# A change to a kernel

A Trainium2 kernel in Tile for eight cores. Each change is traced through the code before it is run; then its result is given, and at the end why.

## The inputs

From the reference program:

~~~python
kernel_name = 'mk_xattn_ffn_d1_seqx_r8_af38a8'
~~~

The reference program's inputs, by name, type and shape, before any split over the cores:

~~~text
x: bfloat16 [16, 256, 128]
ctx_1024: bfloat16 [16, 1601, 128]
L0_xattn_q_w: bfloat16 [128, 128]
L0_xattn_q_b: bfloat16 [128]
L0_xattn_k_w: bfloat16 [128, 128]
L0_xattn_k_b: bfloat16 [128]
L0_xattn_v_w: bfloat16 [128, 128]
L0_xattn_v_b: bfloat16 [128]
L0_xattn_o_w: bfloat16 [128, 128]
L0_xattn_o_b: bfloat16 [128]
L0_ffn_router_w: bfloat16 [8, 128]
L0_ffn_w1: bfloat16 [8, 128, 512]
L0_ffn_w2: bfloat16 [8, 512, 128]
~~~

## The kernel

This version passes the check below.

~~~python
import ml_dtypes
import numpy as np
from concourse import bass, mybir
from concourse.libnrt import CoreAddress, get_dma_mask_from_physical, logical_to_physical_core_id
F32 = mybir.dt.float32
BF = mybir.dt.bfloat16
I32 = mybir.dt.int32
AF = mybir.ActivationFunctionType
ALU = mybir.AluOpType
AX = mybir.AxisListType
ET = mybir.EngineType
NEG = -30000.0
SCALE = 8.0 ** -0.5
CAP = 1281.0
SAFE = 160.0
BIG = 3.0e38
def input_shard_spec():
    ax = ("core_a", "core_b", "hbm")
    return {"x": (ax, None, None), "ctx_1024": (ax, None, None)}
def _pack(cols):
    off, parts, n = {}, [], 0
    for k, a in cols.items():
        off[k] = (n, a.shape[1])
        n += a.shape[1]
        parts.append(a)
    return np.concatenate(parts, 1).astype(ml_dtypes.bfloat16), off
def _consts():
    p = np.arange(128)
    A, B = {}, {}
    pos = np.arange(256, dtype=np.float32)
    freq = 1.0 / 10000.0 ** (np.arange(4, dtype=np.float32) / 4)
    ang = pos[None, :] * freq[(p % 4)][:, None]
    sign = np.where(p % 8 < 4, -1.0, 1.0)[:, None]
    A["cos"] = np.cos(ang)
    A["sin"] = np.sin(ang) * sign
    A["hm"] = np.repeat((np.arange(4)[None, :] == ((p // 8) % 4)[:, None]).astype(float), 64, axis=1)
    A["hb"] = (np.arange(16)[None, :] == (p // 8)[:, None]).astype(float)
    m = np.zeros((128, 2, 2, 128))
    j = np.arange(128)
    for v in range(2):
        for hf in range(2):
            i = (32 * hf + p % 32)[:, None]
            ok = ((j < 64) & (j >= i) & (v == 0)) | ((j >= 64) & (j - 64 <= i))
            m[:, v, hf] = np.where(ok, 0.0, NEG)
    B["mask"] = m.reshape(128, 512)
    B["irep"] = (np.arange(32)[None, :] == (p % 32)[:, None]).astype(float)
    B["triu"] = (p[:, None] < p[None, :]).astype(float)
    B["ones"] = np.ones((128, 128))
    e = np.zeros((4, 32))
    for hh in range(4):
        e[hh, 8 * hh : 8 * hh + 8] = 1.0
    B["eo"] = np.broadcast_to(e.reshape(1, 128), (128, 128))
    mq = np.zeros((128, 2, 128))
    i = (p % 64)[:, None]
    for v in range(2):
        ok = ((j < 64) & (j >= i) & (v == 0)) | ((j >= 64) & (j - 64 <= i))
        mq[:, v] = np.where(ok, 0.0, NEG)
    B["irq"] = (np.arange(64)[None, :] == (p % 64)[:, None]).astype(float)
    B["mq"] = mq.reshape(128, 256)
    return _pack(A), _pack(B)
def kernel(tc, ins, outs):
    nc = tc.nc
    x, ctx = ins["x"], ins["ctx_1024"]
    out = outs[0]
    (caA, offA), (caB, offB) = _consts()
    tabA = nc.inline_tensor(caA, name="tabA")
    tabB = nc.inline_tensor(caB, name="tabB")
    rmask = np.zeros((8, 64), np.float32)
    for r in range(8):
        for q in range(8):
            rmask[r, q * 8 : q * 8 + 8] = 1.0 if q < r else 0.0
    rtab = nc.inline_tensor(rmask, name="rtab")
    groups = [list(range(8))]
    with (
        tc.sbuf_pool(name="sb", bufs=1) as sb,
        tc.psum_pool(name="pbig", bufs=1) as pbig,
        tc.psum_pool(name="psm", bufs=2) as psm,
        tc.manual_schedule(engines={ET.PE, ET.Activation, ET.DVE, ET.Pool}),
    ):
        V, P_, T = nc.vector, nc.gpsimd, nc.tensor
        nc.scalar.preload_act_table_set("natural_log_exp_and_others")
        xt = sb.tile([128, 2, 2, 128], BF, name="xt")
        ct = sb.tile([128, 2, 2, 128], BF, name="ct")
        cA = sb.tile([128, caA.shape[1]], BF, name="cA")
        cB = sb.tile([128, caB.shape[1]], BF, name="cB")
        wn = sb.tile([128, 4, 128], BF, name="wn")
        rwn = sb.tile([8, 128], BF, name="rwn")
        w1 = sb.tile([128, 8, 512], BF, name="w1")
        w2 = sb.tile([128, 8, 4, 128], BF, name="w2")
        rm = sb.tile([1, 8, 8], F32, name="rm")
        brow = sb.tile([128, 2, 2, 128], BF, name="brow")
        bv = sb.tile([128, 128], BF, name="bv")
        bo = sb.tile([128, 128], BF, name="bo")
        def C(k):
            if k in offA:
                a, n = offA[k]
                return cA[:, a : a + n]
            a, n = offB[k]
            return cB[:, a : a + n]
        def big(tag, shape, name):
            return pbig.tile(shape, F32, name=name, tag=tag)
        def sm(shape, name, dt=F32):
            return psm.tile(shape, dt, name=name, tag="sm")
        nc.sync.dma_start(out=xt[:], in_=x.rearrange("b (p j) d -> p b j d", j=2))
        nc.scalar.dma_start(out=ct[:], in_=ctx[:, 0:256, :].rearrange("b (p j) d -> p b j d", j=2))
        nc.sync.dma_start(out=wn[:, 1, :], in_=ins["L0_xattn_k_w"][:, :])
        nc.scalar.dma_start(out=wn[:, 0, :], in_=ins["L0_xattn_q_w"][:, :])
        nc.sync.dma_start(out=cA[:], in_=tabA[:, :])
        nc.sync.dma_start(out=wn[:, 2, :], in_=ins["L0_xattn_v_w"][:, :])
        nc.sync.dma_start(out=cB[:], in_=tabB[:, :])
        nc.sync.dma_start(out=wn[:, 3, :], in_=ins["L0_xattn_o_w"][:, :])
        w1d, w2d = ins["L0_ffn_w1"], ins["L0_ffn_w2"]
        for q in range(2):
            nc.sync.dma_start(out=w1[:, 4 * q : 4 * q + 4, :], in_=w1d[4 * q : 4 * q + 4].rearrange("e h f -> h e f"))
        for q in range(2):
            nc.sync.dma_start(
                out=w2[:, 4 * q : 4 * q + 4], in_=w2d[4 * q : 4 * q + 4].rearrange("e (p c) h -> p e c h", c=4)
            )
        pid = nc.sync.partition_id()
        nc.sync.dma_start(out=rm[:].rearrange("o a b -> o (a b)"), in_=rtab[bass.ds(pid, 1), :])
        idp = sb.tile([128, 256], BF, name="idp")
        ident = idp[:, 0:128]
        wz = sb.tile([128, 512], BF, name="wz")
        vx = sb.tile([128, 2, 4, 4, 160], BF, name="vx")
        ctxT = sb.tile([128, 2, 320], BF, name="ctxT")
        kT = sb.tile([128, 2, 320], BF, name="kT")
        epsc = sb.tile([128, 1], F32, name="epsc")
        alls = sb.tile([128, 8, 2, 256], BF, name="alls")
        lgp = sb.tile([128, 4, 16], F32, name="lgp")
        rep = sb.tile([128, 4, 8], F32, name="rep")
        onef = sb.tile([1, 128], F32, name="onef")
        onr = sb.tile([128, 256], BF, name="onr")
        mhalf = sb.tile([128, 2], F32, name="mhalf")
        ebase = sb.tile([128, 1], F32, name="ebase")
        U32 = mybir.dt.uint32
        V.memset(wz[:].bitcast(U32), 0)
        V.memset(brow[:].rearrange("o i v d -> o (i v d)").bitcast(U32), 0)
        V.memset(idp[:].bitcast(U32), 0)
        P_.memset(bv[:].bitcast(U32), 0)
        P_.memset(bo[:].bitcast(U32), 0)
        def row_load(k, dst):
            P_.dma_start(out=dst, in_=ins[f"L0_xattn_{k}_b"].rearrange("(o d) -> o d", o=1))
        row_load("k", brow[0:1, 1, 0, :])
        row_load("q", brow[0:1, 0, 0, :])
        P_.affine_select(
            out=ident, in_=ident, compare_op=ALU.not_equal, fill=1.0, base=0, pattern=[[-1, 128]], channel_multiplier=1
        )
        P_.affine_select(
            out=idp[:, 128:256].rearrange("p (a h e) -> p a h e", h=2, e=4),
            in_=idp[:, 128:256].rearrange("p (a h e) -> p a h e", h=2, e=4),
            compare_op=ALU.not_equal,
            fill=1.0,
            base=-4,
            pattern=[[-8, 16], [4, 2], [-1, 4]],
            channel_multiplier=1,
        )
        row_load("v", bv[0:1, :])
        row_load("o", bo[0:1, :])
        P_.dma_start(out=rwn[:], in_=ins["L0_ffn_router_w"][:, :])
        P_.memset(ebase[:], float(np.exp(SCALE)))
        P_.memset(lgp[:], BIG)
        P_.memset(rep[:], BIG)
        P_.memset(onef[:], 1.0)
        P_.memset(mhalf[:], -0.5)
        V.memset(epsc[:], 1e-5)
        V.memset(onr[:], 1.0)
        V.memset(ctxT[:, :, 0:64], 0.0)
        V.memset(kT[:, :, 0:64], 0.0)
        vz = vx[:, 0].rearrange("p b c d -> p (b c d)").bitcast(U32)
        V.memset(vz[:, 0:768], 0)
        nc.scalar.copy(
            vz[:, 768:1280].rearrange("p (a c) -> p a c", c=256),
            wz[:].bitcast(U32).unsqueeze(1).to_broadcast([128, 2, 256]),
        )
        wT = sb.tile([128, 2, 256], BF, name="wT")
        wvo = sb.tile([128, 2, 128], BF, name="wvo")
        xnT = sb.tile([128, 2, 256], BF, name="xnT")
        xn = sb.tile([128, 4, 128], BF, name="xn")
        st = sb.tile([128, 4, 6], F32, name="st")
        mv = sb.tile([128, 4, 2], F32, name="mv")
        rs = sb.tile([128, 4], F32, name="rs")
        qr = sb.tile([128, 2, 256], BF, name="qr")
        qx = sb.tile([128, 2, 4, 4, 64], BF, name="qx")
        sq = sb.tile([128, 2, 2, 256], BF, name="sq")
        ra = sb.tile([128, 2, 2, 2, 256], BF, name="ra")
        ke = sb.tile([128, 2, 256], BF, name="ke")
        hmv = C("hm").rearrange("p (h q) -> p h q", h=4)
        csv = cA[:, 0:512].rearrange("p (v s) -> p v s", v=2)
        def warm(dst, n=1):
            for _ in range(n):
                T.matmul(dst, wz[:, 0:128], wz[:], start=True, stop=True, skip_group_check=True)
        def tiles(b):
            return (2 * b, 2 * b + 1)
        def bsl(b):
            return slice(2 * b, 2 * b + 2)
        def ctx_T(b, cp):
            pc = sm([128, 2, 128], f"pc{b}", BF)
            for j in range(2):
                T.transpose(pc[:, j, :], ct[:, b, j, :], ident)
            cp(ctxT[:, b, 64:320].rearrange("d (p j) -> d j p", j=2), pc[:])
        def ln1_bn(b):
            for i in tiles(b):
                V.bn_stats(st[:, i, :], xt[:, b, i % 2, :])
        def ln1_aggr(b):
            for i in tiles(b):
                V.bn_aggr(mv[:, i, :], st[:, i, :])
        def ln1_rs(b):
            nc.scalar.activation(rs[:, bsl(b)], mv[:, bsl(b), 1], AF.Ln, bias=epsc[:], scale=1.0)
            nc.scalar.activation(rs[:, bsl(b)], rs[:, bsl(b)], AF.Exp, scale=-0.5)
        def ln1_apply(b, eng):
            for i in tiles(b):
                eng.tensor_scalar(
                    xn[:, i, :], xt[:, b, i % 2, :], mv[:, i, 0:1], rs[:, i : i + 1], ALU.subtract, ALU.mult
                )
        def x_T(b, cp):
            px = sm([128, 2, 128], f"px{b}", BF)
            for j in range(2):
                T.transpose(px[:, j, :], xn[:, 2 * b + j, :], ident)
            cp(xnT[:, b, :].rearrange("d (p j) -> d j p", j=2), px[:])
        def bias_mm(pq, i):
            for v in range(2):
                T.matmul(pq[:, v, :], brow[:, i, v, :], onr[:], start=(v == 0), stop=False, skip_group_check=True)
        def proj(pq, i, rhs):
            for v in range(2):
                T.matmul(
                    pq[:, v, :],
                    wT[:, i, 128 * v : 128 * v + 128],
                    rhs,
                    start=False,
                    stop=True,
                    skip_group_check=True,
                )
        def rope(eng, src, i, b, dst, cs):
            eng.tensor_tensor(ra[:, i, b, :, cs], src[:, :, cs], csv[:, :, cs], ALU.mult)
            eng.tensor_tensor(dst, ra[:, i, b, 0, cs], ra[:, i, b, 1, cs], ALU.add)
        def expand_q(b, t0, t1):
            n = t1 - t0
            src = qr[:, b, 64 * t0 : 64 * t1].rearrange("p (t q) -> p t q", q=64)
            V.tensor_tensor(
                qx[:, b, t0:t1],
                src.unsqueeze(2).to_broadcast([128, n, 4, 64]),
                hmv.unsqueeze(1).to_broadcast([128, n, 4, 64]),
                ALU.mult,
            )
        flag = sb.tile([1, 2], I32, name="flag")
        pns, oks = {}, {}
        def squares(b):
            V.tensor_tensor(sq[:, 0, b], kT[:, b, 64:320], kT[:, b, 64:320], ALU.mult)
            V.tensor_tensor(sq[:, 1, b], qr[:, b], qr[:, b], ALU.mult)
        def check_a(b):
            pn = pns[b] = sm([128, 512], f"pn{b}")
            for i in range(2):
                for j in range(2):
                    T.matmul(
                        pn[:, 16 * (2 * i + j) : 16 * (2 * i + j) + 16],
                        sq[:, i, b, 128 * j : 128 * j + 128],
                        C("hb"),
                        start=True,
                        stop=True,
                    )
        def check_b1(b):
            mx = oks[b, 0] = sb.tile([128, 1], F32, name=f"mx{b}")
            V.tensor_reduce(mx[:], pns[b][:, 0:64], axis=AX.X, op=ALU.max)
        def check_b2(b):
            ok = oks[b] = sb.tile([128, 1], BF, name=f"ok{b}")
            V.tensor_scalar(ok[:], oks[b, 0][:], SAFE, None, ALU.is_le)
        def check_c(b):
            T.matmul(pns[b][0:1, 256:257], oks[b][:], C("ones")[:, 0:1], start=True, stop=True)
            V.tensor_copy(flag[:, b : b + 1], pns[b][0:1, 256:257])
        def v_mm(b):
            pv = sm([128, 4, 4, 4, 8], f"pv{b}")
            T.matmul(
                pv[:].rearrange("k t g h d -> k t (g h d)"),
                onr[:, 0:128],
                bv[:].unsqueeze(1).to_broadcast([128, 4, 128]),
                start=True,
                stop=False,
                skip_group_check=True,
            )
            for t in range(4):
                T.matmul(
                    pv[:, t].rearrange("k g h d -> k (g h d)"),
                    ctxT[:, b, 64 * t : 64 * t + 128],
                    wvo[:, 0, :],
                    start=False,
                    stop=True,
                    skip_group_check=True,
                )
            return pv
        def v_evac(b, pv, cp):
            cp(
                vx[:, b].rearrange("k t g x -> k (t g) x").rearrange("k a (h x) -> k a h x", x=40)[:, :, :, 0:8],
                pv[:].rearrange("k t g h d -> k (t g) h d"),
            )
        maskv = C("mask").rearrange("p (v f k) -> p v f k", v=2, f=2)
        mqv = C("mq").rearrange("p (v k) -> p v k", v=2)
        irep, irq, eo = C("irep"), C("irq"), C("eo")
        Pt, Sd = {}, {}
        def mask_mm(b, tp, gp):
            S = Sd[b, tp, gp] = big("AB"[gp], [128, 2, 2, 4, 64], f"S{b}{tp}{gp}")
            for ti in range(2):
                for half in range(2):
                    v = 1 if (tp == 0 and ti == 0) else 0
                    for gi in range(2):
                        r = slice(32 * (2 * gp + gi), 32 * (2 * gp + gi) + 32)
                        T.matmul(
                            S[:, gi, ti, :, 32 * half : 32 * half + 32],
                            maskv[r, v, half, :],
                            irep[r, :].unsqueeze(1).to_broadcast([32, 4, 32]),
                            start=(half == 0 and ti == 0),
                            stop=False,
                            skip_group_check=True,
                        )
        def kq_mm(b, tp, gp):
            S = Sd[b, tp, gp]
            for ti in range(2):
                t = 2 * tp + ti
                for gi in range(2):
                    r = slice(32 * (2 * gp + gi), 32 * (2 * gp + gi) + 32)
                    T.matmul(
                        S[:, gi, ti],
                        kT[r, b, 64 * t : 64 * t + 128],
                        qx[r, b, t],
                        start=False,
                        stop=(ti == 1),
                        skip_group_check=True,
                    )
        def exps(b, tp, gp):
            P = Pt[b, tp, gp] = sb.tile([128, 2, 2, 4, 64], BF, name=f"P{b}{tp}{gp}")
            nc.scalar.activation(P[:], Sd[b, tp, gp][:], AF.Exp, scale=SCALE)
        def scores(b, tp, gp):
            mask_mm(b, tp, gp)
            kq_mm(b, tp, gp)
            exps(b, tp, gp)
        def mask_rows(S, tp, h):
            r = slice(64 * h, 64 * h + 64)
            for t0, t1, v in ((0, 1, 1), (1, 2, 0)) if tp == 0 else ((0, 2, 0),):
                T.matmul(
                    S[:, t0:t1],
                    mqv[r, v, :],
                    irq[r, :].unsqueeze(1).to_broadcast([64, 4 * (t1 - t0), 64]),
                    start=(t0 == 0),
                    stop=False,
                    skip_group_check=True,
                )
        def true_max(b):
            Q = sm([128, 2, 4, 64], "Q")
            for tp in range(2):
                for g in range(4):
                    r = slice(32 * g, 32 * g + 32)
                    mask_rows(Q[:], tp, g % 2)
                    for ti in range(2):
                        t = 2 * tp + ti
                        T.matmul(
                            Q[:, ti],
                            kT[r, b, 64 * t : 64 * t + 128],
                            qx[r, b, t],
                            start=False,
                            stop=(ti == 1),
                            skip_group_check=True,
                        )
                    m = sb.tile([128, 512], F32, name="fm", tag="fm")
                    D = sb.tile([128, 512], F32, name="fd", tag="fd")
                    V.tensor_copy(D[:], Q[:].rearrange("k t h q -> k (t h q)"))
                    P_.partition_all_reduce(m[:], D[:], 128, bass.bass_isa.ReduceOp.max)
                    V.tensor_tensor(D[:], D[:], m[:], ALU.subtract)
                    P_.tensor_tensor(
                        Pt[b, tp, g // 2][:, g % 2].rearrange("k t h q -> k (t h q)"),
                        ebase[:].to_broadcast([128, 512]),
                        D[:],
                        ALU.pow,
                    )
        def guard(b):
            (rv,) = nc.values_load_multi_w_load_instructions(
                flag[0:1, b : b + 1], engines=[ET.PE, ET.DVE, ET.Pool], min_val=0, max_val=128
            )[1]
            with tc.If(rv < 128, preferred_fallthrough_block=False):
                true_max(b)
        cn = sb.tile([128, 2, 256], BF, name="cn")
        cds = {}
        def pv_den(b, tp):
            cd = cds[b, tp] = big(f"C{tp}", [128, 2, 128], f"cd{b}{tp}")
            for hh in range(4):
                for g in range(4):
                    T.matmul(
                        cd[32 * g : 32 * g + 32, 1, :],
                        eo[:, 32 * hh : 32 * hh + 32],
                        Pt[b, tp, g // 2][:, g % 2, :, hh, :],
                        start=(hh == 0),
                        stop=False,
                        skip_group_check=True,
                    )
            for hh in range(4):
                for ti in range(2):
                    t = 2 * tp + ti
                    for g in range(4):
                        T.matmul(
                            cd[32 * g : 32 * g + 32, 0, 64 * ti : 64 * ti + 64],
                            vx[:, b, t, g, 32 * hh : 32 * hh + 32],
                            Pt[b, tp, g // 2][:, g % 2, ti, hh, :],
                            start=False,
                            stop=(hh == 3 and ti == 1),
                            skip_group_check=True,
                        )
        def norm(b, tp):
            cd = cds[b, tp]
            ts = slice(128 * tp, 128 * tp + 128)
            rd = sb.tile([128, 128], F32, name=f"rd{b}{tp}")
            V.reciprocal(rd[:], cd[:, 1, :])
            V.tensor_tensor(cn[:, b, ts], cd[:, 0, :], rd[:], ALU.mult)
        x1 = sb.tile([128, 4, 128], F32, name="x1")
        hb = sb.tile([128, 4, 128], BF, name="hb")
        hT = sb.tile([128, 2, 256], BF, name="hT")
        acc = sb.tile([128, 4, 128], F32, name="acc")
        st2 = sb.tile([128, 4, 6], F32, name="st2")
        mv2 = sb.tile([128, 4, 2], F32, name="mv2")
        ve = sb.tile([128, 4], F32, name="ve")
        rs2 = sb.tile([128, 4], F32, name="rs2")
        r1 = sb.tile([128, 4], F32, name="r1")
        m1 = sb.tile([128, 4], F32, name="m1")
        x1T = sb.tile([128, 2, 256], F32, name="x1T")
        rwT = sb.tile([128, 8], BF, name="rwT")
        rcT = sb.tile([128, 8], F32, name="rcT")
        m8 = sb.tile([128, 4, 8], F32, name="m8")
        mr = sb.tile([128, 4, 16], F32, name="mr")
        M = sb.tile([128, 4, 8], BF, name="M")
        sh = sb.tile([128, 4], F32, name="sh")
        Gp = sb.tile([128, 4, 8], F32, name="Gp")
        def cnj(b):
            return cn[:, b, :].rearrange("d (p j) -> d j p", j=2)
        rwp = {}
        def router_a():
            prw = rwp[0] = sm([128, 8], "prw")
            T.matmul(prw[:], rwn[:], ident[0:8, 0:8], start=True, stop=False, skip_group_check=True)
            nc.scalar.mul(rwT[:], prw[:], -1.0 / 128)
        def router_b():
            T.matmul(rwp[0][:], C("ones"), rwT[:], start=False, stop=True, skip_group_check=True)
            nc.scalar.copy(rcT[:], rwp[0][:])
        pops = {}
        def x1_pre(b):
            pp = pops[b] = sm([128, 2, 2, 128], f"po{b}")
            kw = dict(stop=False, skip_group_check=True)
            T.matmul(pp[:, 0], ident, xt[:, b], start=True, **kw)
            T.matmul(
                pp[:, 0], onr[:, 0:128], bo[:].unsqueeze(1).to_broadcast([128, 2, 128]), start=False, **kw
            )
            T.matmul(pp[:, 1], bo[:], onr[:], start=False, **kw)
            for j in range(2):
                T.matmul(pp[:, 1, j], xt[:, b, j, :], ident, start=False, **kw)
        def x1_mm(b):
            pp = pops[b]
            kw = dict(start=False, stop=True, skip_group_check=True)
            for j in range(2):
                T.matmul(pp[:, 0, j], cnj(b)[:, j, :], wvo[:, 1, :], **kw)
            T.matmul(pp[:, 1], wvo[:, 1, :], cnj(b), **kw)
        def x1_evac(b, cp):
            cp(x1[:, bsl(b)], pops[b][:, 0])
        def x1T_evac(b, cp):
            cp(x1T[:, b, :].rearrange("d (j p) -> d j p", j=2), pops[b][:, 1])
        def logit_mm(b):
            pl = sm([128, 2, 8], f"pl{b}")
            for j in range(2):
                T.matmul(pl[:, j, :], x1T[:, b, 128 * j : 128 * j + 128], rcT[:], start=True, stop=True)
            return pl
        def top_cp(b, pl):
            V.tensor_copy(lgp[:, bsl(b), 0:8], pl[:])
        def top_a(b):
            for i in tiles(b):
                V.max(m8[:, i, :], lgp[:, i, 0:8])
            V.tensor_copy(rep[:, bsl(b), 0:2], m8[:, bsl(b), 0:2])
        def top_b(b):
            for i in tiles(b):
                V.match_replace(
                    out=mr[:, i, :], in_to_replace=rep[:, i, :], in_values=lgp[:, i, :], imm_value=-BIG
                )
            V.tensor_scalar(M[:, bsl(b)], mr[:, bsl(b), 0:8], -BIG, 0.5, ALU.is_equal, ALU.mult)
        def ln2_stats(b):
            for i in tiles(b):
                V.bn_stats(st2[:, i, :], pops[b][:, 0, i % 2])
            for i in tiles(b):
                V.bn_aggr(mv2[:, i, :], st2[:, i, :])
        def ln2_rs(b):
            V.tensor_scalar(ve[:, bsl(b)], mv2[:, bsl(b), 1], 1e-5, None, ALU.add)
            P_.tensor_tensor(rs2[:, bsl(b)], ve[:, bsl(b)], mhalf[:], ALU.pow)
        def ln2_apply(b):
            for i in tiles(b):
                V.tensor_scalar(
                    hb[:, i, :], x1[:, i, :], mv2[:, i, 0:1], rs2[:, i : i + 1], ALU.subtract, ALU.mult
                )
        def h_T(b, cp):
            ph = sm([128, 2, 128], f"ph{b}", BF)
            for j in range(2):
                T.transpose(ph[:, j, :], hb[:, 2 * b + j, :], ident)
            cp(hT[:, b, :].rearrange("d (j p) -> d j p", j=2), ph[:])
        def acc_init(b):
            P_.tensor_scalar(r1[:, bsl(b)], rs2[:, bsl(b)], 1.0, None, ALU.add)
            P_.tensor_tensor(m1[:, bsl(b)], rs2[:, bsl(b)], mv2[:, bsl(b), 0], ALU.mult)
            for i in tiles(b):
                P_.tensor_scalar(
                    acc[:, i, :], x1[:, i, :], r1[:, i : i + 1], m1[:, i : i + 1], ALU.mult, ALU.subtract
                )
        def gate_a(b):
            P_.tensor_tensor(sh[:, bsl(b)], m8[:, bsl(b), 0], m8[:, bsl(b), 1], ALU.add)
            P_.tensor_scalar(sh[:, bsl(b)], sh[:, bsl(b)], 0.5, None, ALU.mult)
            for i in tiles(b):
                P_.tensor_scalar(
                    Gp[:, i, :], lgp[:, i, 0:8], sh[:, i : i + 1], rs2[:, i : i + 1], ALU.subtract, ALU.mult
                )
        def gate_b(b):
            nc.scalar.activation(Gp[:, bsl(b)], Gp[:, bsl(b)], AF.Tanh)
        def gate_c(b):
            V.scalar_tensor_tensor(Gp[:, bsl(b)], Gp[:, bsl(b)], 1.0, M[:, bsl(b)], ALU.add, ALU.mult)
        w1v = w1[:].rearrange("h e (p c) -> h e c p", c=4)
        fin = sb.tile([128, 4, 128], BF, name="fin")
        G = sb.tile([128, 4, 8], F32, name="G")
        hids = {}
        def mm1(b, e):
            k = (8 * b + e) % 3
            hid = hids[b, e] = sb.tile([128, 4, 256], BF, name="hid", tag="hid", bufs=16)
            if k < 2:
                parts = [(big("AB"[k], [128, 4, 256], "H"), 0, 4)]
            else:
                parts = [(big(f"C{i}", [128, 2, 256], "Hc"), 2 * i, 2 * i + 2) for i in range(2)]
            for H, c0, c1 in parts:
                for c in range(c0, c1):
                    T.matmul(H[:, c - c0, :], w1v[:, e, c, :], hT[:, b, :], start=True, stop=True)
                nc.scalar.activation(hid[:, c0:c1], H[:], AF.Silu)
        def mm2(b, e, js, O=None):
            hid = hids[b, e]
            if O is None:
                O = sm([128, len(js), 128], "O")
            for n, j in enumerate(js):
                for c in range(4):
                    T.matmul(
                        O[:, n, :], hid[:, c, 128 * j : 128 * j + 128], w2[:, e, c, :], start=(c == 0), stop=(c == 3)
                    )
            for n, j in enumerate(js):
                i = 2 * b + j
                dst = fin if e == 7 else acc
                V.scalar_tensor_tensor(
                    dst[:, i, :], O[:, n, :], G[:, i, e : e + 1], acc[:, i, :], ALU.mult, ALU.add
                )
        lo, hi, al = slice(0, 128), slice(128, 256), slice(0, 256)
        sc = nc.scalar.copy
        vc = V.tensor_copy
        wvp = big("A", [128, 256], "wvp")
        wzp = big("B", [128, 512], "wzp")
        wkp = big("C0", [128, 256], "wkp")
        wqp = big("C1", [128, 256], "wqp")
        warm(wzp[:], 5)
        ln1_bn(0)
        ln1_aggr(0)
        ln1_bn(1)
        ln1_aggr(1)
        ctx_T(0, vc)
        ln1_rs(0)
        ln1_rs(1)
        T.matmul(wkp[:], wn[:, 1, :], idp[:], start=True, stop=True)
        sc(wT[:, 1, :], wkp[:])
        T.matmul(wqp[:], wn[:, 0, :], idp[:], start=True, stop=True)
        sc(wT[:, 0, :], wqp[:])
        ctx_T(1, sc)
        warm(wzp[:], 1)
        pk0 = big("B", [128, 2, 256], "pk0")
        bp = brow[:].rearrange("o i v (a h d) -> o i v a h d", h=2, d=4)
        for h in range(2):
            vc(bp[0:1, :, 1, :, h, :], bp[0:1, :, 0, :, 1 - h, :])
        ln1_apply(0, V)
        bias_mm(pk0, 1)
        proj(pk0, 1, ctxT[:, 0, 64:320])
        x_T(0, sc)
        ln1_apply(1, P_)
        pq0 = big("C0", [128, 2, 256], "pq0")
        bias_mm(pq0, 0)
        proj(pq0, 0, xnT[:, 0, :])
        for i in range(2):
            T.matmul(wvp[:, 128 * i : 128 * i + 128], wn[:, 2 + i, :], ident, start=True, stop=True)
        sc(wvo[:].rearrange("p a b -> p (a b)"), wvp[:])
        rope(V, pk0, 1, 0, kT[:, 0, 64:192], lo)
        rope(V, pq0, 0, 0, qr[:, 0, lo], lo)
        expand_q(0, 0, 2)
        pk1 = sm([128, 2, 256], "pk1")
        bias_mm(pk1, 1)
        proj(pk1, 1, ctxT[:, 1, 64:320])
        sc(ke[:], pk1[:])
        x_T(1, sc)
        mask_mm(0, 0, 0)
        pv0 = v_mm(0)
        v_evac(0, pv0, sc)
        kq_mm(0, 0, 0)
        exps(0, 0, 0)
        rope(V, pk0, 1, 0, kT[:, 0, 192:320], hi)
        rope(V, pq0, 0, 0, qr[:, 0, hi], hi)
        scores(0, 0, 1)
        pq1 = big("C1", [128, 2, 256], "pq1")
        bias_mm(pq1, 0)
        proj(pq1, 0, xnT[:, 1, :])
        wz2 = sm([128, 512], "wz2")
        warm(wz2[:], 2)
        expand_q(0, 2, 4)
        squares(0)
        rope(P_, ke[:], 1, 1, kT[:, 1, 64:320], al)
        P_.memset(vx[:, 1].rearrange("p b c d -> p (b c d)").bitcast(U32), 0)
        check_a(0)
        scores(0, 1, 0)
        V.tensor_tensor(ra[:, 0, 1], pq1[:], csv, ALU.mult)
        check_b1(0)
        V.tensor_tensor(qr[:, 1, :], ra[:, 0, 1, 0], ra[:, 0, 1, 1], ALU.add)
        check_b2(0)
        expand_q(1, 0, 4)
        scores(0, 1, 1)
        check_c(0)
        pv1 = v_mm(1)
        v_evac(1, pv1, sc)
        scores(1, 0, 0)
        guard(0)
        squares(1)
        check_a(1)
        check_b1(1)
        check_b2(1)
        scores(1, 0, 1)
        check_c(1)
        wz6 = big("C1", [128, 512], "wz6")
        warm(wz6[:], 3)
        scores(1, 1, 0)
        pv_den(0, 0)
        scores(1, 1, 1)
        pv_den(0, 1)
        x1_pre(0)
        guard(1)
        norm(0, 0)
        norm(0, 1)
        router_a()
        nc.scalar.preload_act_table_set("silu_and_others")
        x1_mm(0)
        ln2_stats(0)
        ln2_rs(0)
        pv_den(1, 0)
        router_b()
        x1T_evac(0, sc)
        x1_evac(0, sc)
        pv_den(1, 1)
        norm(1, 0)
        pl0 = logit_mm(0)
        norm(1, 1)
        x1_pre(1)
        wz5 = big("A", [128, 512], "wz5")
        warm(wz5[:], 2)
        ln2_apply(0)
        x1_mm(1)
        h_T(0, sc)
        acc_init(0)
        top_cp(0, pl0)
        top_a(0)
        mm1(0, 0)
        top_b(0)
        gate_a(0)
        x1T_evac(1, vc)
        pl1 = logit_mm(1)
        mm1(0, 1)
        ln2_stats(1)
        ln2_rs(1)
        top_cp(1, pl1)
        top_a(1)
        top_b(1)
        x1_evac(1, sc)
        mm1(0, 2)
        gate_b(0)
        pcnt = sm([1, 8], "pcnt")
        for i in range(4):
            T.matmul(pcnt[:], C("ones")[:, 0:1], M[:, i, :], start=(i == 0), stop=(i == 3))
        mine = sb.tile([1, 8], F32, name="mine")
        V.tensor_copy(mine[:], pcnt[:])
        every = sb.tile([1, 8, 8], F32, name="every")
        ev = sb.tile([1, 8, 8], F32, name="ev")
        offs = sb.tile([1, 8], F32, name="offs")
        mm1(0, 3)
        with tc.collective(replica_groups=groups, shared_outs=[every[:]], sems=1) as cc:
            (recv,) = cc.sems
            n = cc.remote_dma_broadcast_einops(every[:], mine[:], remote_sem=recv, repeat="R p f -> S p R f")
            ln2_apply(1)
            h_T(1, vc)
            gate_a(1)
            pr = sm([128, 4, 8], "pr")
            for b in range(2):
                for j in range(2):
                    i = 2 * b + j
                    terms = [(C("triu"), M[:, 2 * b, :]), (C("triu"), M[:, 2 * b + 1, :])]
                    if j == 1:
                        terms.append((ident, M[:, 2 * b, :]))
                    if b == 1:
                        terms += [(C("ones"), M[:, 0, :]), (C("ones"), M[:, 1, :])]
                    for k, (l, r) in enumerate(terms):
                        T.matmul(pr[:, i, :], l, r, start=(i == 0 and k == 0), stop=False, skip_group_check=True)
            gate_b(1)
            mm1(0, 4)
            cc.wait_inc(recv, n, acquire=[every[:]])
        acc_init(1)
        P_.memset(alls[:].rearrange("p a b c -> p (a b c)").bitcast(U32), 0)
        V.tensor_tensor(ev[:], every[:], rm[:], ALU.mult)
        V.tensor_reduce(offs[:], ev[:].rearrange("o r e -> o e r"), axis=AX.X, op=ALU.add)
        T.matmul(
            pr[:], onef[:], offs[:].unsqueeze(1).to_broadcast([1, 4, 8]), start=False, stop=True, skip_group_check=True
        )
        gate_c(0)
        gate_c(1)
        V.scalar_tensor_tensor(G[:], pr[:], 0.5 * CAP, Gp[:], ALU.is_lt, ALU.mult)
        mm1(0, 5)
        mm1(0, 6)
        mm1(0, 7)
        for e in range(8):
            mm1(1, e)
            mm2(0, e, (0, 1))
        for e in range(8):
            O = sm([128, 2, 128], "O") if e % 4 < 2 else big(f"C{e % 2}", [128, 2, 128], "O")
            mm2(1, e, (0, 1), O)
        pieces = (("b0", slice(1, 8)), ("b1", slice(1, 4)), ("b1", slice(4, 8)))
        finv = fin[:].rearrange("p i d -> p (i d)")
        def region(piece, t, r):
            if piece == "b0":
                return (t[:, r, 0], finv[:, 0:256])
            return (t[:, r, 1], finv[:, 256:512])
        with tc.collective(replica_groups=groups, shared_outs=[alls[:]], sems=3) as cc:
            for stage in ((0,), (1, 2)):
                for arm in tc.SwitchCoreId([ET.Pool], n=128):
                    lg0 = arm.logical - arm.logical % 8
                    rank = arm.logical % 8
                    t_phys = logical_to_physical_core_id(lg0)
                    if rank == 0:
                        if stage[0] == 0:
                            cc.wait_entry_barrier(synchronizes=[])
                        for k in stage:
                            piece, rr = pieces[k]
                            tot = 0
                            for r in range(rr.start, rr.stop):
                                m = get_dma_mask_from_physical(logical_to_physical_core_id(lg0 + r), t_phys)
                                tot += bin(m).count("1")
                            cc.wait_inc(cc.sems[k], tot, acquire=[region(piece, alls, rr)[0]])
                    else:
                        t = CoreAddress.from_physical(t_phys)
                        for k in stage:
                            piece, rr = pieces[k]
                            if rr.start <= rank < rr.stop:
                                dst, src = region(piece, alls, rank)
                                cc.remote_dma(
                                    dst,
                                    src,
                                    remote_sem=cc.sems[k],
                                    pid=t.pnc,
                                    routing_id=t.rid,
                                    dma_engine_mask=get_dma_mask_from_physical(arm.pa.phys, t_phys),
                                )
        ov = out.rearrange("(r b) (p j) d -> b p r (j d)", b=2, j=2)
        nc.sync.dma_start(out=ov[0, :, 1:8], in_=alls[:, 1:8, 0])
        for b in range(2):
            nc.scalar.dma_start(
                out=out[b].rearrange("(p j) d -> p j d", j=2), in_=fin[:, 2 * b : 2 * b + 2, :]
            )
        nc.sync.dma_start(out=ov[1, :, 1:4], in_=alls[:, 1:4, 1])
        nc.sync.dma_start(out=ov[1, :, 4:8], in_=alls[:, 4:8, 1])
~~~

## The check

Each version is built for the chip and then run in the instruction-level simulator with its race detector on. The run must end, and the outputs must be finite and agree with the reference within bounds. A version can fail by a data race, a semaphore race, a deadlock, NaN or inf, wrong values, a read of memory that it has not written, or a refusal by the build. The simulator fills memory that was never written with NaN and refuses most reads of bytes that still belong to an earlier tile. Tile gives a tile its slot at its first write; tiles of one tag take their slots in the order in which the code first writes them, while other ready work may be reordered; a deadlock over slots is found when the kernel is built.

## Change 1, to the kernel above

~~~diff
--- before.py
+++ after.py
@@ -12,7 +12,7 @@
 NEG = -30000.0
 SCALE = 8.0 ** -0.5
 CAP = 1281.0
-SAFE = 160.0
+SAFE = 110.0
 BIG = 3.0e38
 def input_shard_spec():
     ax = ("core_a", "core_b", "hbm")
@@ -402,12 +402,17 @@
                             stop=(hh == 3 and ti == 1),
                             skip_group_check=True,
                         )
+        rds = {}
+        def recip(b, tp, act):
+            rd = rds[b, tp] = sb.tile([128, 128], F32, name=f"rd{b}{tp}")
+            if act:
+                nc.scalar.activation(rd[:], cds[b, tp][:, 1, :], AF.Ln)
+                nc.scalar.activation(rd[:], rd[:], AF.Exp, scale=-1.0)
+            else:
+                V.reciprocal(rd[:], cds[b, tp][:, 1, :])
         def norm(b, tp):
-            cd = cds[b, tp]
             ts = slice(128 * tp, 128 * tp + 128)
-            rd = sb.tile([128, 128], F32, name=f"rd{b}{tp}")
-            V.reciprocal(rd[:], cd[:, 1, :])
-            V.tensor_tensor(cn[:, b, ts], cd[:, 0, :], rd[:], ALU.mult)
+            V.tensor_tensor(cn[:, b, ts], cds[b, tp][:, 0, :], rds[b, tp][:], ALU.mult)
         x1 = sb.tile([128, 4, 128], F32, name="x1")
         hb = sb.tile([128, 4, 128], BF, name="hb")
         hT = sb.tile([128, 2, 256], BF, name="hT")
@@ -432,10 +437,10 @@
         def router_a():
             prw = rwp[0] = sm([128, 8], "prw")
             T.matmul(prw[:], rwn[:], ident[0:8, 0:8], start=True, stop=False, skip_group_check=True)
-            nc.scalar.mul(rwT[:], prw[:], -1.0 / 128)
+            V.tensor_scalar(rwT[:], prw[:], -1.0 / 128, None, ALU.mult)
         def router_b():
             T.matmul(rwp[0][:], C("ones"), rwT[:], start=False, stop=True, skip_group_check=True)
-            nc.scalar.copy(rcT[:], rwp[0][:])
+            V.tensor_copy(rcT[:], rwp[0][:])
         pops = {}
         def x1_pre(b):
             pp = pops[b] = sm([128, 2, 2, 128], f"po{b}")
@@ -623,32 +628,36 @@
         wz6 = big("C1", [128, 512], "wz6")
         warm(wz6[:], 3)
         scores(1, 1, 0)
+        scores(1, 1, 1)
+        router_a()
         pv_den(0, 0)
-        scores(1, 1, 1)
+        recip(0, 0, False)
         pv_den(0, 1)
+        recip(0, 1, True)
         x1_pre(0)
         guard(1)
         norm(0, 0)
         norm(0, 1)
-        router_a()
-        nc.scalar.preload_act_table_set("silu_and_others")
+        router_b()
         x1_mm(0)
         ln2_stats(0)
         ln2_rs(0)
         pv_den(1, 0)
-        router_b()
+        recip(1, 0, True)
         x1T_evac(0, sc)
         x1_evac(0, sc)
         pv_den(1, 1)
         norm(1, 0)
+        recip(1, 1, True)
+        nc.scalar.preload_act_table_set("silu_and_others")
         pl0 = logit_mm(0)
-        norm(1, 1)
         x1_pre(1)
         wz5 = big("A", [128, 512], "wz5")
         warm(wz5[:], 2)
         ln2_apply(0)
+        norm(1, 1)
+        h_T(0, vc)
         x1_mm(1)
-        h_T(0, sc)
         acc_init(0)
         top_cp(0, pl0)
         top_a(0)
~~~

### Trace

1. The diff, in order.
 - `SAFE` goes from 160.0 to 110.0. It is used in `check_b2`.
 - A new `recip(b, tp, act)` writes `rd{b}{tp}`, [128,128] F32 in SBUF. It uses either ACT (Ln, then Exp with scale -1.0) or `V.reciprocal`, and reads `cds[b, tp][:, 1, :]` (tags C0/C1). `norm` keeps only the multiply.
 - `router_a` and `router_b` evacuate `prw` (tag "sm") on DVE instead of ACT.
 - Call order: `scores(1, 1, 1)` and `router_a()` move ahead of `pv_den(0, 0)`. `router_b()` comes after `guard(1)` and the two norms. Four `recip` calls are added, and the silu table preload moves after `recip(1, 1, True)`.
 - `norm(1, 1)` moves to after `ln2_apply(0)`. `h_T(0, sc)` becomes `h_T(0, vc)` and moves before `x1_mm(1)`.

2. `SAFE`. `flag` counts the partitions whose value is at or below the bound, and `guard` takes the slow path when `rv < 128`. A smaller bound only sends more inputs to `true_max`. The largest unguarded score is about 110 × 0.3536 = 38.9, so a sum of 128 terms stays below about 128·e^38.9, near 1e19, which is finite in fp32. The new value also limits the operand given to Ln. No fault here.

3. `recip` operands. ACT reads PSUM fp32 and writes SBUF fp32, which is legal for that engine. `rd` is written under `rds[b, tp]` before each norm: (0,0), (0,1), (1,0) and (1,1) each have their `recip` call above the matching `norm` call. Old and new code allocate the same four `rd` names with the same shape, so SBUF does not grow.

4. Activation tables. Is Ln or Exp reached under the silu set? The initial preload is "natural_log_exp_and_others", which the Trainium skill's ScalarE page lists as holding both exp and ln. The silu preload now follows `recip(1, 1, True)`, the last Ln/Exp call. `x1T_evac(0, sc)` and `x1_evac(0, sc)` are copies, which that page calls filler in every set. The ordering is consistent.

5. Tags A, B, C0 and C1. `scores(1, 1, 1)` writes B, whose previous holder S101 ends at `exps(1, 0, 1)`, earlier on ACT. `cd00` takes C0. `cd01` takes C1 after `wz6`. `cd10` takes C0 once `norm(0, 0)` has read `cd00`, and that norm precedes it on DVE. `cd11` takes C1 after `norm(0, 1)`. None of these needs an instruction queued behind its own waiter.

6. Tag "sm" around `guard(1)`. The pool is `tc.psum_pool(name="psm", bufs=2)`, so the tag has two slots. First writes in code order from here are pn1 (`check_a(1)`), prw (`router_a`), po0 (`x1_pre(0)`), Q (`true_max(1)` inside `guard(1)`).
 - pn1's last reader is the `tensor_copy` into `flag` in `check_c(1)`, ahead of `router_a`, so prw and po0 both obtain slots.
 - prw is written again by `T.matmul(rwp[0][:], C("ones"), rwT[:], start=False, ...)` and read by `V.tensor_copy(rcT[:], rwp[0][:])`. Both are in `router_b()`, now after `guard(1)`.
 - po0 is written by `x1_mm(0)` and read by `ln2_stats(0)`, `x1T_evac(0, sc)` and `x1_evac(0, sc)`, all after `guard(1)`.
 
 Can Q get a slot? Both are held. Q's first write is `mask_rows(Q[:], ...)` on PE within the If. The release it needs, prw's, requires a PE matmul and a DVE copy that the code places after the If. `tc.manual_schedule(engines={ET.PE, ET.Activation, ET.DVE, ET.Pool})` names all the engines involved; the printed lines do not define how it orders work around an If. Taken as written order, this is a cycle: Q waits for `router_b`, and `router_b` waits behind Q on PE. That the branch may not run does not help a builder that has to allocate Q.
 
 In the old order, prw was first written after the guard, so only po0 was live beside Q.

7. Tag "sm" around `h_T(0, vc)`, taken separately and assuming step 6 were passed. After the guard, prw ends at `router_b` and po0 ends at `x1_evac(0, sc)`, leaving two free slots.
 - `pl0 = logit_mm(0)` takes one. Its reader is `top_cp(0, pl0)`, a `V.tensor_copy`.
 - `x1_pre(1)` writes po1 into the other. po1 is read by `x1T_evac(1, vc)`, `ln2_stats(1)` and `x1_evac(1, sc)`, all well below.
 - `h_T(0, vc)` needs a third tile, ph0. The PE transposes into ph0 must wait for pl0's release, which is the DVE copy in `top_cp(0, pl0)`.
 
 Where does `top_cp(0, pl0)` stand on DVE? The DVE order now reads `ln2_apply(0)`, `norm(1, 1)`, the `vc` copy of `h_T(0, vc)` out of ph0, and then `top_cp(0, pl0)`; `acc_init(0)` between them is on Pool. The copy waits for the transposes, the transposes wait for `top_cp`, and `top_cp` is queued behind the copy. `tc.manual_schedule` lists `ET.DVE`, so in this kernel DVE is taken in written order and a copy that waits cannot be passed.
 
 Before the change, the evacuation was `sc` on ACT. DVE could reach `top_cp` after `ln2_apply(0)`, free pl0, and let the transposes proceed. Only the move of the copy to DVE closes this cycle, and no branch is involved.

8. Could po1 give ph0 its slot instead? `x1_mm(1)` is the last PE writer of po1 and now follows `h_T(0, vc)` on PE. po1's DVE reader `x1T_evac(1, vc)` is after `top_cp(0, pl0)`, and its ACT reader `x1_evac(1, sc)` is later still. The alternative slot sits behind the same blockage.

9. Remaining places. `router_a` on DVE reads prw from PSUM and writes SBUF `rwT`; `router_b`'s DVE copy writes `rcT` before `logit_mm(0)` reads it. Both operands are legal. `norm(1, 1)` writes `cn` before `x1_mm(1)` reads it. `ln2_apply(0)` needs `x1_evac(0, sc)`, which ACT reaches without waiting for DVE beyond earlier work. The collective sections are untouched.

10. Weighing. Two independent slot cycles appear on the two-slot "sm" tag. The first is Q in `guard(1)` against prw held across it. The second, ph0 against pl0 with the copy and `top_cp` both on DVE, holds for any input under the written order. A slot deadlock is found while the kernel is built, before any value is compared. The forecast is a deadlock, met first at Q's allocation, with the `h_T(0, vc)` cycle behind it.

Verdict before the run: it deadlocks (chance of passing: 3 in 100).

### Result

The version deadlocked.

~~~text
concourse.bass_interp.DeadlockException: Deadlock detected!
Tile Q_677 (needed by I-676, BassTileConditionalBlock from kernel.py::377) is waiting for a slot of tag 'sm' of pool 'psm' (bufs=2); all of that tag's slots are held by po0_658, prw_552.
If the tiles on a line above must be live at the same time, raise bufs= for their tag or give some of them another tag.
Core 0, ins I-754, InstTensorTensor from kernel.py::415 deadlocked waiting for instruction I-676, BassTileConditionalBlock from kernel.py::377 to start in instruction I-754
Core 0, ins I-755, InstTensorTensor from kernel.py::415 deadlocked waiting for instruction I-754, InstTensorTensor from kernel.py::415 to start in instruction I-755
Core 0, ins I-756, InstMatmult from kernel.py::442 deadlocked waiting for instruction I-676, BassTileConditionalBlock from kernel.py::377 to start in instruction I-756
Core 0, ins I-757, InstTensorCopy from kernel.py::443 deadlocked waiting for instruction I-756, InstMatmult from kernel.py::442 to complete in instruction I-757
Core 0, ins I-757, InstTensorCopy from kernel.py::443 deadlocked waiting for instruction I-755, InstTensorTensor from kernel.py::415 to start in instruction I-757
Core 0, ins I-758, InstMatmult from kernel.py::459 deadlocked waiting for instruction I-755, InstTensorTensor from kernel.py::415 to complete in instruction I-758
Core 0, ins I-758, InstMatmult from kernel.py::459 deadlocked waiting for instruction I-754, InstTensorTensor from kernel.py::415 to complete in instruction I-758
Core 0, ins I-758, InstMatmult from kernel.py::459 deadlocked waiting for instruction I-756, InstMatmult from kernel.py::442 to start in instruction I-758
Core 0, ins I-759, InstMatmult from kernel.py::459 deadlocked waiting for in
~~~

## Trying a fix

Step 6 found it: Q_677, needed by I-676, the If of `guard(1)`, lacks an 'sm' slot while po0_658 and prw_552 fill bufs=2; I-756 and I-757 are `router_b`, behind I-676. `router_b()` must precede the guard. Step 7's ph0 cycle needs `top_cp(0, pl0)` before `h_T(0, vc)`.

~~~diff
--- before.py
+++ after.py
@@ -635,9 +635,9 @@
         pv_den(0, 1)
         recip(0, 1, True)
+        router_b()
         x1_pre(0)
         guard(1)
         norm(0, 0)
         norm(0, 1)
-        router_b()
         x1_mm(0)
         ln2_stats(0)
@@ -657,8 +657,8 @@
         ln2_apply(0)
         norm(1, 1)
+        top_cp(0, pl0)
         h_T(0, vc)
         x1_mm(1)
         acc_init(0)
-        top_cp(0, pl0)
         top_a(0)
         mm1(0, 0)
~~~

With `router_b()` ahead of `x1_pre(0)`, prw is released before the If, so only po0 stands beside Q. With `top_cp(0, pl0)` ahead of the copy of ph0 on DVE, pl0 yields its slot while po1 keeps the other. No tile is added. What remains is risk that the deadlock hid: the values of Ln and Exp on the denominators, or another ordering fault. Those look sound, so a pass is likely. Chance of passing: 88 in 100.

The patched version passed the check.

The run confirms that the two moves together build and pass; it was not made on a chip. It does not test the `top_cp(0, pl0)` hunk alone, so the ph0 cycle that the hunk removes remains a reading of the code. The patch cures the fault. It gives up placing `router_b()` after the guard and copying ph0 ahead of pl0 on DVE. All three evacuations moved to DVE, in `router_a`, `router_b` and `h_T(0, vc)`, stay, and the printed code shows no other place to mend.

## Why change 1 failed

The rule comes from the message and the code: a tile held across the If counts against bufs together with the tiles that the block allocates, even if the branch is not taken. Before the change, `router_a()` stood after `guard(1)`. A second rule fits step 7, though no run showed that cycle: the copy that frees a slot must not be queued behind one that needs the slot. There, `h_T(0, sc)` on ACT was the protection.

On a chip. The build stops while the instructions are being ordered, so no program exists and nothing reaches a chip.

The trace in hindsight. The forecast was right, and step 6 decided it. That step marked the ordering of work around the If under `tc.manual_schedule` as not printed; the message settles it, since work placed after the block waits for the block to start.

The second cycle of steps 7 and 8 holds on a recount: two slots, three tiles, and `h_T(0, vc)` ahead of `top_cp(0, pl0)` on DVE. The printed message does not reach it, so it is likely but not shown by a run. The patched version lacks it, because `top_cp(0, pl0)` now comes first and frees a slot for ph0 beside po1.

To carry over. When a change moves a tile's first write ahead of a conditional block, or its last use behind one, count the tiles of that tag still live across the block plus those the block itself allocates, and compare with bufs. When an evacuation moves to another in-order engine, check that the copy which frees the slot its tile waits for is not queued behind it.
